# A change to a kernel

A Trainium2 kernel in Tile. Each change is traced through the code before it is run; then its result is given, and at the end why.

## The inputs

From the reference program:

~~~python
kernel_name = 'mk_gnn_ffn_d1_gnn_r8_61dbb5'
~~~

The reference program's inputs, by name, type and shape:

~~~text
x: float32 [1250, 512]
src: int32 [41250]
dst: int32 [41250]
L0_gnn_W1: float32 [128, 512]
L0_gnn_b1: float32 [128]
L0_gnn_W2: float32 [64, 128]
L0_gnn_b2: float32 [64]
L0_gnn_Wd1: float32 [128, 64]
L0_gnn_bd1: float32 [128]
L0_gnn_Wd2: float32 [256, 128]
L0_gnn_bd2: float32 [256]
L0_gnn_Wd3: float32 [512, 256]
L0_gnn_bd3: float32 [512]
L0_ffn_expert_weights: float32 [512, 2]
L0_ffn_expert_indices: int32 [512, 2]
L0_ffn_w1: float32 [8, 512, 256]
L0_ffn_w2: float32 [8, 256, 512]
~~~

## The kernel

This version passes the check below. Parts that the changes do not touch are left out, as marked.

~~~python
from contextlib import ExitStack
import concourse.bass as bass
import concourse.tile as tile
from concourse import mybir
from concourse.masks import make_identity
from concourse._compat import with_exitstack
F32 = mybir.dt.float32
F16 = mybir.dt.float16
BF16 = mybir.dt.bfloat16
U16 = mybir.dt.uint16
I32 = mybir.dt.int32
AF = mybir.ActivationFunctionType
OP = mybir.AluOpType
P = 128
LN_EPS = 1e-5
def kernel_body(tc, *args):
    nc = tc.nc
    with tc.tile_pool(name="flag", bufs=1) as pool:
        flag = pool.tile([1, 1], I32, name="flag")
        earlier = sorted_path(tc, flag, *args)
        missed = nc.values_load(flag[0:1, 0:1], min_val=0, max_val=1)
        with tc.If(missed == 1):
            general_path(tc, earlier, *args)
GN = 6
SL = 256
WIN = 896
GB = 8
SG = 16
LATE = 2
TW = 16
CAP = 160
SHARED = ((0, 1, 2, 3), (4, 5, 6, 7))
LAYER = (4, 6, 8, 10, 12)
# ... lines 34 to 56 left out
):
    nc = tc.nc
    N, D = x.shape
    E = src.shape[0]
    HID = W1T.shape[1]
    LAT = W2T.shape[1]
    D1 = Wd1T.shape[1]
    D2 = Wd2T.shape[1]
    NT = (N + P - 1) // P
    KD = D // P
    K2 = D2 // P
    TOK, TOPK = ew.shape
    TT = TOK // P
    NE, _, FF = w1.shape
    KF = FF // P
    assert HID == P and D1 == P and D == 512 and TOK == 512 and 2 * LAT == P
    NG = (N + GN - 1) // GN
    LASTG = (NG - 1) // SG * SG
    CG = (NG + 1) // 2
    NK = GN * NT
    HT = SL // P
    assert HT == 2 and CG <= P and NT <= TW and GB * NK <= 512
    assert LATE * NT % 4 == 0 and NK % 4 == 0
    def rows(t):
        return min(P, N - t * P)
    NF = N // P
    chunks = [(c, min(512, N - c)) for c in range(0, N, 512)]
    WAHEAD = 3
    MORE = 2
    REST = CAP - P
    ST = NE + len(SHARED)
    share_of = {e: b for b, es in enumerate(SHARED) for e in es}
    assert TOPK == 2 and REST == 32 and KF * CAP <= 512
    assert sorted(share_of) == list(range(NE)) and all(len(es) * REST <= P for es in SHARED)
    ctx.enter_context(tc.manual_schedule())
    const = ctx.enter_context(tc.tile_pool(name="const", bufs=1))
    big = ctx.enter_context(tc.tile_pool(name="big", bufs=1))
    wring = ctx.enter_context(tc.tile_pool(name="wring", bufs=WAHEAD))
    work = ctx.enter_context(tc.tile_pool(name="work", bufs=2))
    dram = ctx.enter_context(tc.tile_pool(name="dram", bufs=1, space=bass.MemoryType.DRAM))
    held = ctx.enter_context(tc.tile_pool(name="held", bufs=len(chunks), space=bass.MemoryType.PSUM))
    graph_only = ctx.enter_context(ExitStack())
    graph = graph_only.enter_context(tc.tile_pool(name="graph", bufs=1))
    ohp = graph_only.enter_context(tc.tile_pool(name="ohp", bufs=3))
    accs = graph_only.enter_context(tc.tile_pool(name="accs", bufs=2, space=bass.MemoryType.PSUM))
    mixed = graph_only.enter_context(tc.tile_pool(name="mixed", bufs=3, space=bass.MemoryType.PSUM))
    def held_bank(name):
        return held.tile([P, 512], F32, tag="held", name=name)
    def bank(name):
        return mixed.tile([P, 512], F32, tag="mixed", name=name)
# ... lines 107 to 109 left out
    win = graph.tile([CG, 2, WIN], I32)
    rest = []
    for c in range(2):
        starts = [min(max(slope * (c * CG + p) - half, 0), last) for p in range(CG)]
        inner = [p for p in range(CG) if 0 < starts[p] < last]
        lo, hi = inner[0], inner[0] + len(inner) // 16 * 16
        cuts = sorted({0, lo, hi, inner[-1] + 1, CG})
        for a, b in zip(cuts[:-1], cuts[1:]):
# ... lines 118 to 127 left out
    for to, of in rest:
        nc.scalar.dma_start(out=to, in_=of)
    xs = big.tile([P, NT, D], F32)
    W1s = const.tile([P, KD, HID], F32)
    SOON = 5
    def load_x(t, q):
        return q.dma_start(out=xs[: rows(t), t, :], in_=x[t * P : t * P + rows(t)]).ins
    for t in range(SOON):
        load_x(t, nc.sync)
        if t == 0:
            nc.sync.dma_start(out=W1s, in_=W1T.rearrange("(k p) f -> p k f", p=P))
    ews = const.tile([P, TT, TOPK], F32)
    eis = const.tile([P, TT, TOPK], I32)
    nc.sync.dma_start(out=eis, in_=ei.rearrange("(t p) k -> p t k", p=P))
    nc.sync.dma_start(out=ews, in_=ew.rearrange("(t p) k -> p t k", p=P))
    gi = const.tile([CG, 2], F32)
# ... lines 144 to 146 left out
    iota_m = const.tile([P, P], F16)
# ... lines 148 to 150 left out
    iota_n = const.tile([P, GN, NT], F16)
# ... lines 152 to 159 left out
    ident = const.tile([P, P], F32)
    make_identity(nc, ident)
    node0 = const.tile([CG, 2], F32)
    nc.vector.tensor_scalar(node0, gi, float(GN), None, op0=OP.mult)
    first = const.tile([CG, 2], F32)
    nc.vector.tensor_scalar(first, gi, float(slope), float(half), op0=OP.mult, op1=OP.subtract)
    nc.vector.tensor_scalar(first, first, 0.0, float(last), op0=OP.max, op1=OP.min)
    lead = const.tile([CG, 2, 2], F32)
    nc.vector.tensor_scalar(lead[:, 0, :], gi, -float(GN), None, op0=OP.mult)
    nc.vector.tensor_scalar(lead[:, 1, :], gi, -float(GN * TW), None, op0=OP.mult)
    ones16 = const.tile([P, 1], F16)
    nc.vector.memset(ones16, 1.0)
    ones = const.tile([P, 1], F32)
    nc.vector.memset(ones, 1.0)
    eps = const.tile([P, 1], F32)
    nc.vector.memset(eps, LN_EPS)
    warm = const.tile([P, 1], F32)
    nc.scalar.activation(warm, eps, AF.Sqrt)
    ident16 = const.tile([P, P], F16)
    nc.vector.tensor_copy(ident16, ident)
    identb = const.tile([P, P], BF16)
    nc.vector.tensor_copy(identb, ident)
    mv = const.tile([P, NT, 2], F32)
    deg = const.tile([P, NT], F32)
    root = const.tile([P, NT], F32)
    dcol = const.tile([P, NT], F32)
    hs = graph.tile([P, NT, HID], F32)
    h2 = graph.tile([P, NT, LAT], F32)
    if NF < NT:
# ... lines 189 to 192 left out
        nc.vector.memset(deg[edge:, NF:], 0.0)
        nc.vector.memset(hs[edge:, NF, :], 0.0)
        nc.vector.memset(h2[edge:, NF, :], 0.0)
    lates = [graph.tile([P, SG, NK], F16, name=f"on1_{i}") for i in range(3)]
    for late in lates:
        nc.vector.memset(late, 0.0)
    iota_d = graph.tile([P, 2, HT * CG, GN], F16)
# ... lines 200 to 205 left out
    less = const.tile([CG, 2], F32)
    begin = const.tile([CG, 2], I32)
    sg = graph.tile([CG, 2, SL], I32)
    dg = graph.tile([CG, 2, SL], I32)
    gathers = []
    winh = win.bitcast(U16).rearrange("p c (w two) -> p c w two", two=2)
    for c in range(2):
        junk = graph.tile([CG, WIN], F16, tag="junk", name=f"junk{c}")
# ... lines 214 to 222 left out
        nc.vector.tensor_scalar(
# ... lines 224 to 227 left out
            op0=OP.add,
            op1=OP.min,
        )
        for a, to in ((dst, dg), (src, sg)):
# ... lines 232 to 239 left out
    for t in range(SOON, NT):
        ins = load_x(t, nc.sync)
        if t == SOON:
            tc.add_manual_dep(
# ... lines 244 to 248 left out
    PER = 512 // HID
    products = [held_bank(f"ph{j}") for j in range((NT + PER - 1) // PER)]
    def statistics(t):
        r = rows(t)
        st = work.tile([P, 6], F32, tag="st", name=f"st{t}")
        nc.vector.bn_stats(st[:r], xs[:r, t, :])
        nc.vector.bn_aggr(mv[:r, t, :], st[:r])
    xTs = {}
    centered = {}
    def center(t):
        r = rows(t)
        centered[t] = work.tile([P, D], F32, tag="xc", name=f"xc{t}")
        nc.scalar.activation(
            centered[t][:r], xs[:r, t, :], AF.Identity, bias=mv[:r, t, 0:1], scale=-1.0
        )
    def turned(t):
        r = rows(t)
        if t not in centered:
            center(t)
        xc = centered.pop(t)
        pt = bank(f"pt{t}").rearrange("p (k r) -> p k r", k=KD)
        for k in range(KD):
            nc.tensor.transpose(pt[:, k, :r], xc[:r, k * P : (k + 1) * P], ident[:r, :r])
        xTs[t] = work.tile([P, KD, P], F32, tag="xT", name=f"xT{t}")
        nc.scalar.copy(xTs[t][:, :, :r], pt[:, :, :r])
    def product(t):
        r = rows(t)
        xT = xTs.pop(t)
        to = products[t // PER][:r, (t % PER) * HID : (t % PER + 1) * HID]
        for k in range(KD):
            nc.tensor.matmul(to, xT[:, k, :r], W1s[:, k, :], start=(k == 0), stop=(k == KD - 1))
    keys_m = graph.tile([P, 2 * CG, HT, 4], F16)
    keys_n = graph.tile([P, 2 * CG, HT, 4], F16)
    keys_d = graph.tile([P, 2, HT * CG, 2], F16)
    def keys(c):
        def new(dt, name):
            return graph.tile([CG, SL], dt, tag=name, name=f"{name}{c}")
        key_d = new(F16, "key_d")
        nc.scalar.activation(key_d, dg[:, c, :], AF.Identity, bias=lead[:, 0, c : c + 1])
        scaled = new(F32, "scaled")
        nc.scalar.activation(
            scaled, dg[:, c, :], AF.Identity, bias=lead[:, 1, c : c + 1], scale=float(TW)
        )
        return key_d, scaled
    def more_keys(c, key_d, scaled):
        def new(dt, name):
            return graph.tile([CG, SL], dt, tag=name, name=f"{name}{c}")
        hi7 = new(I32, "hi7")
        nc.vector.tensor_single_scalar(hi7, sg[:, c, :], 7, op=OP.logical_shift_right)
        key_m = new(F16, "key_m")
        nc.vector.scalar_tensor_tensor(
            key_m, hi7, float(-P), sg[:, c, :], op0=OP.mult, op1=OP.add
        )
        key_n = new(F16, "key_n")
        nc.vector.tensor_tensor(key_n, scaled, hi7, op=OP.add)
        return key_m, key_n, key_d
    def turn_keys(c, key_m, key_n, key_d):
        for key, to, name, copy in (
            (key_m, keys_m, "m", nc.scalar.copy),
            (key_n, keys_n, "n", nc.scalar.copy if c else nc.vector.tensor_copy),
            (key_d, keys_d, "d", nc.scalar.copy),
        ):
            pk = bank(f"pk{name}{c}")
            for h in range(HT):
                nc.tensor.matmul(
                    pk[:, h * CG : (h + 1) * CG],
                    key[:, h * P : (h + 1) * P],
                    ident16[:CG, :CG],
                    start=True,
                    stop=True,
                )
            view = pk[:, : HT * CG]
            if name == "d":
                copy(to[:, c], view.unsqueeze(2).broadcast_to([P, HT * CG, 2]))
            else:
                view = view.rearrange("p (h g) -> p g h", h=HT)
                copy(to[:, c * CG : (c + 1) * CG], view.unsqueeze(3).broadcast_to([P, CG, HT, 4]))
    line = dram.tile([NT * P], F32, name="line")
    drow = big.tile([P, N], F32)
    rrow = win.rearrange("p c w -> p (c w)").bitcast(F32)[0:1, :N]
    ohd = graph.tile([P, HT, 2 * CG, GN], F16)
    def degree_rows(c):
        nc.vector.tensor_tensor(
            ohd[:, :, c * CG : (c + 1) * CG].rearrange("p h g (a f) -> p h g a f", f=2),
            iota_d[:, c].rearrange("p (h g) (a f) -> p h g a f", h=HT, f=2),
            keys_d[:, c]
            .rearrange("p (h g) f -> p h g f", h=HT)
            .unsqueeze(3)
            .broadcast_to([P, HT, CG, GN // 2, 2]),
            op=OP.is_equal,
        )
    nodes = ohd.rearrange("p h g i -> p h (g i)")
    def degree_sums():
        pd = bank("pd")
        for t in range(NT):
# ... lines 344 to 352 left out
        for r, ts in ((P, slice(0, NF)), (rows(NT - 1), slice(NF, NT))):
            nc.scalar.activation(root[:r, ts], pd[:r, ts], AF.Sqrt, bias=ones[:r])
        for r, ts in ((P, slice(0, NF)), (rows(NT - 1), slice(NF, NT))):
            nc.scalar.copy(deg[:r, ts], pd[:r, ts])
    def degree_row():
        for c, w in chunks:
            pr = bank(f"pr{c}")
            for h in range(HT):
                nc.tensor.matmul(
                    pr[0:1, :w], ones16, nodes[:, h, c : c + w], start=(h == 0), stop=(h == HT - 1)
                )
            nc.scalar.activation(rrow[:, c : c + w], pr[0:1, :w], AF.Sqrt, bias=ones[0:1])
    def degree_inverse():
        nc.vector.reciprocal(dcol, root)
        nc.vector.tensor_mul(dcol2, dcol, dcol)
        nc.sync.dma_start(out=line.rearrange("(t p) -> p t", p=P), in_=dcol)
        nc.sync.dma_start(
            out=drow, in_=bass.AP(tensor=line.tensor, offset=line.offset, ap=[[0, P], [1, N]])
        )
    cuts = []
    slot = [0]
    def cut(h, parts, name, later=0):
        r, n = h.shape[0], h.free_size()
        low = work.tile([P, 512], F32, tag="low32", name=f"low{name}")[:r, :n]
        low = low.rearrange("p (a b) -> p a b", b=h.shape[2])
        nc.scalar.copy(parts[0], h)
        def middle():
            nc.vector.tensor_sub(low, h, parts[0])
            nc.scalar.copy(parts[1], low)
            cuts.append((slot[0], lambda: nc.vector.tensor_sub(parts[2], low, parts[1])))
        cuts.append((slot[0] + later, middle))
    def cut_on():
        ready = [c for c in cuts if c[0] < slot[0]][:2]
        for c in ready:
            cuts.remove(c)
            c[1]()
        slot[0] += 1
    hp = [graph.tile([P, NT, HID], BF16, name=f"hp{i}") for i in range(3)]
    scale = const.tile([P, NT], F32)
    dcol2 = const.tile([P, NT], F32)
    sd = const.tile([P, NT], F32)
    def deviations(a, b):
        nc.scalar.activation(sd[:, a:b], mv[:, a:b, 1], AF.Sqrt, bias=eps)
    def scales(a, b):
        nc.vector.reciprocal(scale[:, a:b], sd[:, a:b])
        nc.vector.scalar_tensor_tensor(
            scale[:, a:b], scale[:, a:b], -1.0, dcol[:, a:b], op0=OP.mult, op1=OP.mult
        )
    def scaled_parts(j):
        ts = range(j * PER, min(NT, (j + 1) * PER))
        for t in ts:
            r = rows(t)
            nc.scalar.mul(
                hs[:r, t, :],
                products[j][:r, (t - ts[0]) * HID : (t - ts[0] + 1) * HID],
                scale[:r, t : t + 1],
            )
        s = slice(ts[0], ts[-1] + 1)
        cut(hs[:, s, :], [q[:, s, :] for q in hp], f"h{j}", 1)
    T = big.tile([P, NT, NG * GN], BF16)
    supers = [(g, min(SG, NG - g)) for g in range(0, NG, SG)]
    def onehot(to, iota, key):
        n = iota.shape[1]
        j = key.shape[1]
        nc.vector.tensor_tensor(
            to.rearrange("p j (a f) -> p j a f", f=4),
            iota.rearrange("p (a f) -> p a f", f=4).unsqueeze(1).broadcast_to([P, j, n // 4, 4]),
            key.unsqueeze(2).broadcast_to([P, j, n // 4, 4]),
            op=OP.is_equal,
        )
    def source_rows(g0, ng):
        om = ohp.tile([P, SG * HT, P], F16, tag="om", name=f"om{g0}")
        km = keys_m.rearrange("p g h f -> p (g h) f")
        onehot(om[:, : ng * HT], iota_m, km[:, g0 * HT : (g0 + ng) * HT])
        return om
    def target_rows(g0, ng):
        on0 = ohp.tile([P, SG, NK], F16, tag="on0", name=f"on0_{g0}")
        onehot(on0[:, :ng], iota_n, keys_n[:, g0 : g0 + ng, 0, :])
        on1 = lates[g0 // SG % len(lates)]
        n0 = LATE * NT if g0 < LASTG else 0
        onehot(on1[:, :ng, n0:], iota_n[:, n0:], keys_n[:, g0 : g0 + ng, 1, :])
        return on0, on1
    def count(g0, ng, oh, at):
        om, on0, on1 = oh
        acc = accs.tile([P, 512], F32, tag="acc", name=f"acc{g0}")
# ... lines 438 to 452 left out
        )
    pieces = []
    def fill(n):
        for _ in range(min(n, len(pieces))):
            pieces.pop(0)()
    h1T = graph.tile([P, N], F32)
    h2hm = big.tile([P, NT, 2 * LAT], BF16)
    h2lo = big.tile([P, NT, LAT], BF16)
    def spread(ps, c, w, t, stationaries, start, stop, row0=0):
        r = rows(t)
        lo, hi = max(c, t * P), min(c + w, t * P + r)
        whole = [(s, m, T[:r, t, c : c + w], 0, w) for s, m in stationaries]
        loops = []
# ... lines 466 to 469 left out
        for i, (s, m, moving, a, b) in enumerate(order):
            nc.tensor.matmul(
# ... lines 472 to 474 left out
                start=start and i == 0,
                stop=stop and i == len(order) - 1,
            )
    def first_layer(c, w):
        box = {}
        def part(t):
            if t == 0:
                box["ps"] = bank(f"l1_{c}")
                nc.tensor.matmul(
                    box["ps"][:, :w], b1r, rrow[:, c : c + w], start=True, stop=False
                )
            spread(box["ps"], c, w, t, [(q, HID) for q in hp], False, t == NT - 1)
        def finish():
            nc.scalar.activation(h1T[:, c : c + w], box["ps"][:, :w], AF.Relu)
        def second():
# ... lines 490 to 501 left out
            s = slice(ts[0], ts[-1] + 1)
            cut(h2[:, s, :], [h2hm[:, s, :LAT], h2hm[:, s, LAT:], h2lo[:, s, :]], f"g{c}")
        pieces.extend([lambda t=t: part(t) for t in range(NT)])
        pieces.append(finish)
        pieces.append(second)
    sums = {}
    def second_parts(c, w, ts, thick):
        def part(t):
            if t == 0 and thick:
                sums[c] = held_bank(f"l2_{c}")
            pair = (h2hm, 2 * LAT) if thick else (h2lo, LAT)
            row0 = 0 if thick else t % 2 * LAT
            spread(sums[c], c, w, t, [pair], t == 0 and thick, t == NT - 1 and thick, row0)
        return [lambda t=t: part(t) for t in ts]
    Wd2s = const.tile([P, D2], F32)
    Wd3s = const.tile([P, K2, D], F32)
    bd3s = const.tile([P, D], F32)
    first_w, second_w = {}, {}
    def ring_of(e):
        return wring if e % (WAHEAD + MORE) < WAHEAD else wpost
    def load_first(e):
        if e < NE:
            first_w[e] = ring_of(e).tile([P, KD, FF], F32, tag="w1", name=f"w1_{e}")
            nc.sync.dma_start(out=first_w[e], in_=w1[e].rearrange("(k p) f -> p k f", p=P))
    def load_second(e):
        if e < NE:
            second_w[e] = ring_of(e).tile([P, KF, D], F32, tag="w2", name=f"w2_{e}")
            nc.sync.dma_start(out=second_w[e], in_=w2[e].rearrange("(k p) f -> p k f", p=P))
    def load_expert(e):
        load_first(e)
        load_second(e)
    statistics(0)
    center(0)
    statistics(1)
    center(1)
    first_keys = keys(0)
    turned(0)
    turned(1)
    statistics(2)
    first_keys = more_keys(0, *first_keys)
    turn_keys(0, *first_keys)
    late_keys = keys(1)
    center(2)
    product(0)
    product(1)
    made = {0: (source_rows(*supers[0]),)}
    statistics(3)
    turned(2)
    made[0] = (*made[0], *target_rows(*supers[0]))
    center(3)
    product(2)
    turned(3)
    late_keys = more_keys(1, *late_keys)
    statistics(4)
    W2s = const.tile([P, LAT], F32)
    nc.sync.dma_start(out=W2s, in_=W2T)
    Wd1s = const.tile([P, D1], F32)
    for k in range(2):
        nc.sync.dma_start(out=Wd1s[k * LAT : (k + 1) * LAT, :], in_=Wd1T)
    def column(a, n, name):
        t = const.tile([n, 1], F32, name=name)
        nc.sync.dma_start(out=t, in_=a.rearrange("(p o) -> p o", o=1))
        return t
    b1r = const.tile([1, HID], F32)
# ... lines 566 to 568 left out
    bd2s = [column(bd2[k * P : (k + 1) * P], P, f"bd2s{k}") for k in range(K2)]
    nc.sync.dma_start(out=Wd2s, in_=Wd2T)
    nc.sync.dma_start(out=Wd3s, in_=Wd3T.rearrange("(k p) f -> p k f", p=P))
    nc.sync.dma_start(
        out=bd3s, in_=bass.AP(tensor=bd3.tensor, offset=bd3.offset, ap=[[0, P], [1, D]])
    )
    def weights():
        for e in range(WAHEAD):
            load_expert(e)
    bias1 = const.tile([P, 1], F32)
    def latent_bias():
        pb = bank("pb")
        nc.tensor.matmul(pb[:, 0:1], Wd1s[:LAT], b2s, start=True, stop=True)
        nc.scalar.activation(bias1, pb[:, 0:1], AF.Identity, bias=bd1s)
    steps = "f1 s0 f2 s1 f3 s2 s3 s8 f4 f5 s4 f6 s5 f7 s6 s9 s7"
    BL = TT * TOPK
    LC = 6
    oh = const.tile([P, BL, NE], F16)
    upto = const.tile([P, BL + 1, NE], F16)
    tri = const.tile([P, P], F16)
    every = const.tile([P, P], F16)
    ids = const.tile([P, BL], F32)
    info = const.tile([P, BL, LC], BF16)
    ranks = const.tile([P, BL, NE], F32)
    refused = const.tile([P, BL + TT], F32)
    at_row = graph.tile([P, BL, P], BF16)
    parts = const.tile([P, BL, LC, ST], BF16)
    lists = const.tile([P, LC, ST], F32)
    row = const.tile([P, 1], F32)
    aside = const.tile([P, ST], F32)
    tokens = const.tile([P, ST], I32)
    targets = const.tile([P, ST], I32)
    wslot = const.tile([P, ST], F32)
    pool = nc.gpsimd
    def router_pairs():
        pool.memset(tri, 1.0)
        pool.affine_select(
# ... lines 606 to 608 left out
            compare_op=OP.is_gt,
            fill=0.0,
            base=0,
            channel_multiplier=-1,
# ... lines 613 to 625 left out
        e = const.tile([P, TT, TOPK], F32, name="e")
        diff = const.tile([P, TT], F32, name="diff")
        share = const.tile([P, TT, TOPK], F32, name="share")
        a = const.tile([P, TT], F32, name="wa")
        b = const.tile([P, TT], F32, name="wb")
# ... lines 631 to 636 left out
        def chosen(to, w, op):
            pool.tensor_single_scalar(to, diff, 0.0, op=op)
            pool.tensor_mul(to, to, w)
# ... lines 640 to 643 left out
        total = const.tile([P, TT], F32, name="total")
        twice = const.tile([P, TOPK, TT], F32, name="twice")
# ... lines 646 to 650 left out
        for k in range(TOPK):
            pool.tensor_mul(a, twice[:, k, :], total)
            pool.tensor_add(share[:, :, k], share[:, :, k], a)
            pool.tensor_single_scalar(a, twice[:, 1 - k, :], -float(2 * NE), op=OP.mult)
            pool.tensor_add(pair[:, :, k], pair[:, :, k], a)
        for b in range(BL):
# ... lines 657 to 660 left out
        for i, step in enumerate((1, 2, 4)):
            to = upto[:, 1:] if step == 4 else const.tile([P, BL, NE], F16, name=f"run{i}")
# ... lines 663 to 665 left out
        base = const.tile([P, BL], F32, name="base")
# ... lines 667 to 684 left out
        for i in range(2, 5):
            pool.tensor_copy(info[:, :, i], left)
            if i < 4:
                pool.tensor_sub(left, left, info[:, :, i])
    def router_ranks():
        pr = bank("pr")[:, : BL * NE]
        nc.tensor.matmul(
            pr, every, upto[:, :BL].rearrange("p b e -> p (b e)"), start=True, stop=False
        )
        nc.tensor.matmul(pr, tri, oh.rearrange("p b e -> p (b e)"), start=False, stop=True)
        nc.scalar.copy(ranks, pr.rearrange("p (b e) -> p b e", e=NE))
    def router_places():
# ... lines 697 to 702 left out
        def new(name):
            return const.tile([P, BL], F32, name=name)
        beyond, batch, chunk, at = new("beyond"), new("batch"), new("chunk"), new("at")
        pool.tensor_single_scalar(beyond, rank, float(P), op=OP.is_ge)
        pool.tensor_single_scalar(chunk, ids, -1.0, op=OP.mult)
        pool.tensor_scalar(at, ids, float(REST), -float(P), op0=OP.mult, op1=OP.add)
        for b in range(1, len(SHARED)):
            e0 = SHARED[b][0]
            pool.tensor_single_scalar(batch, ids, float(e0), op=OP.is_ge)
            pool.tensor_add(chunk, chunk, batch)
            pool.tensor_single_scalar(
                batch, batch, float(REST * (SHARED[b - 1][0] - e0)), op=OP.mult
            )
            pool.tensor_add(at, at, batch)
# ... lines 717 to 725 left out
        none = new("none")
        pool.tensor_single_scalar(none, refused[:, :BL], float(ST), op=OP.mult)
        pool.tensor_add(chunk, chunk, none)
        pool.tensor_single_scalar(none[:, :TT], refused[:, BL:], float(2 * ST), op=OP.mult)
        pool.tensor_add(chunks_of[:, :, 1], chunks_of[:, :, 1], none[:, :TT])
        in_chunk = const.tile([P, BL, ST], BF16, name="in_chunk")
# ... lines 732 to 738 left out
        pool.tensor_tensor(
            parts,
            in_chunk.unsqueeze(2).broadcast_to([P, BL, LC, ST]),
            info.unsqueeze(3).broadcast_to([P, BL, LC, ST]),
            op=OP.mult,
        )
    def router_lists():
        pl = bank("pl")
        for b in range(BL):
            nc.tensor.matmul(
                pl[:, : LC * ST],
                at_row[:, b, :],
                parts[:, b].rearrange("p c j -> p (c j)"),
                start=(b == 0),
                stop=(b == BL - 1),
            )
        nc.scalar.copy(lists, pl[:, : LC * ST].rearrange("p (c j) -> p c j", j=ST))
    def router_tokens():
        token, other = lists[:, 0], lists[:, 1]
        pool.tensor_add(token, token, other)
        pool.tensor_single_scalar(tokens, token, float(TOK), op=OP.add)
        pool.tensor_single_scalar(other, token, 0.0, op=OP.is_equal)
        pool.tensor_mul(other, other, aside)
        pool.tensor_add(token, token, lists[:, 5])
        pool.tensor_add(token, token, other)
        pool.tensor_single_scalar(targets, token, float(TOK), op=OP.add)
        pool.tensor_add(wslot, lists[:, 4], lists[:, 3])
        pool.tensor_add(wslot, wslot, lists[:, 2])
    results_d = dram.tile([TOPK * TOK + ST * P, D], F32, name="results_d")
    def clear_results():
        zero = graph.tile([P, D], F32, name="zero")
        nc.vector.memset(zero, 0.0)
        nc.sync.dma_start(
            out=results_d[: TOPK * TOK].rearrange("(t p) d -> p t d", p=P),
            in_=zero.unsqueeze(1).broadcast_to([P, TOPK * TT, D]),
        )
    def both(f, *ts):
        return [lambda t=t: f(t) for t in ts]
    SPLIT = PER * (NT // PER)
    plan = {
        (0, 0): both(product, 3) + [lambda: turn_keys(1, *late_keys)],
        (0, 2): both(statistics, 5),
        (0, 1): both(turned, 4, 5),
        (0, 3): both(statistics, 6) + both(degree_rows, 0, 1),
        (1, 0): both(product, 4) + [degree_sums] + both(turned, 6),
        (1, 2): both(statistics, 7),
        (1, 1): [lambda: deviations(0, SPLIT)] + both(product, 5) + both(turned, 7),
        (1, 3): both(statistics, 8) + [degree_inverse, lambda: scales(0, SPLIT), weights],
        (2, 0): both(product, 6) + both(turned, 8) + both(scaled_parts, 0),
        (2, 2): both(statistics, 9),
        (2, 1): [lambda: deviations(SPLIT, NT)] + both(product, 7) + both(turned, 9),
        (2, 3): [lambda: scales(SPLIT, NT)],
        (3, 0): both(product, 8) + both(scaled_parts, 1),
        (3, 1): both(product, 9) + both(scaled_parts, 2) + [degree_row],
    }
    router_pairs()
    plan[(2, 0)] = plan[(2, 0)] + [router_ranks, router_places]
    plan[(5, 1)] = [latent_bias]
    plan[(5, 3)] = [clear_results]
    plan[(11, 1)] = [router_lists, router_tokens]
    done = 0
    for k, (g0, ng) in enumerate(supers):
        om, on0, on1 = made.pop(k)
        for at in range(0, SG, GB):
            if k + 1 < len(supers):
                if at == 0:
                    ahead = (source_rows(*supers[k + 1]),)
                else:
                    made[k + 1] = (*ahead, *target_rows(*supers[k + 1]))
            if at < ng:
                count(g0 + at, min(GB, ng - at), (om, on0, on1), at)
            for step in plan.get((k, at // GB), ()):
                step()
            cut_on()
            if k >= LAYER[0]:
                fill(3)
            for step in plan.get((k, 2 + at // GB), ()):
                step()
        ready = min(N, (g0 + ng) * GN)
        if k + 1 in LAYER:
            first_layer(done, ready - done)
            done = ready
    c0, c1, c2 = chunks
    def add_last_bias(t):
        r = rows(t)
        nc.vector.tensor_add(xs[:r, t, :], xs[:r, t, :], bd3s[:r])
    for t in range(TT):
        add_last_bias(t)
    begun = done // P
    half = TT + 2
    fill(len(pieces))
    first_layer(done, N - done)
    last = pieces.pop()
    def thick(c, ts):
        return second_parts(*c, ts, thick=True)
    def thin(c, ts):
        return second_parts(*c, ts, thick=False)
    pieces.extend(thick(c0, range(half)) + thin(c0, range(half)))
    pieces.append(last)
    pieces.extend(thick(c0, range(half, begun)) + thin(c0, range(half, begun)))
    pieces.extend(thick(c1, range(begun)))
    while pieces:
        fill(1)
        cut_on()
    while cuts:
        cut_on()
    pieces.extend(thin(c0, range(begun, NT)) + thick(c0, range(begun, NT)))
    fill(len(pieces))
    graph_only.close()
    XG = 5
    YB = 4
    post = ctx.enter_context(tc.tile_pool(name="post", bufs=1, reuse_waits="tile"))
    rings = ctx.enter_context(tc.tile_pool(name="rings", bufs=XG, reuse_waits="tile"))
    ybufs = ctx.enter_context(tc.tile_pool(name="ybufs", bufs=YB, reuse_waits="tile"))
    wpost = ctx.enter_context(tc.tile_pool(name="wpost", bufs=MORE, reuse_waits="tile"))
    psum = ctx.enter_context(
        tc.tile_pool(name="psum", bufs=5, space=bass.MemoryType.PSUM, reuse_waits="tile")
    )
    def bank(name):
        return psum.tile([P, 512], F32, tag="ps", name=name)
    z, y1, y2 = {}, {}, {}
    def latent(c, w):
        z[c] = work.tile([P, 512], F32, tag="z", name=f"z{c}")
        nc.vector.tensor_mul(z[c][:, :w], sums[c][:, :w], drow[:, c : c + w])
    def decode1(c, w):
        p1 = bank(f"pd1_{c}")
        nc.tensor.matmul(p1[:, :w], Wd1s, z[c][:, :w], start=True, stop=True)
        y1[c] = work.tile([P, 512], F32, tag="y1", name=f"y1_{c}")
        nc.scalar.activation(y1[c][:, :w], p1[:, :w], AF.Relu, bias=bias1)
    def decode2(c, w):
        y2[c] = post.tile([P, K2, 512], F32, tag=f"y2_{c}", name=f"y2_{c}")
        for k in range(K2):
            p2 = bank(f"pd2_{c}_{k}")
            nc.tensor.matmul(
                p2[:, :w], Wd2s[:, k * P : (k + 1) * P], y1[c][:, :w], start=True, stop=True
            )
            nc.scalar.activation(y2[c][:, k, :w], p2[:, :w], AF.Relu, bias=bd2s[k])
    def decode3(c, t):
        r = rows(t)
        p3 = bank(f"pd3_{t}")
        for k in range(K2):
            nc.tensor.matmul(
                p3[:r],
                y2[c][:, k, t * P - c : t * P - c + r],
                Wd3s[:, k, :],
                start=(k == 0),
                stop=(k == K2 - 1),
            )
        nc.vector.tensor_add(xs[:r, t, :], p3[:r], xs[:r, t, :])
        if t >= TT:
            q = nc.sync if t < AHEAD else nc.scalar
            q.dma_start(out=out[t * P : t * P + r, :], in_=xs[:r, t, :])
    x2 = post.tile([P, TT, D], F32)
    mv2 = post.tile([P, TT, 2], F32)
    sd2 = post.tile([P, TT], F32)
    rs2 = post.tile([P, TT], F32)
    x2d = dram.tile([TOK + 1, D], F32, name="x2d")
    zeros = post.tile([1, D], F32)
    pool.memset(zeros, 0.0)
    nc.sync.dma_start(out=x2d[TOK : TOK + 1, :], in_=zeros)
    xg = {}
    def second_stats(t):
        st = work.tile([P, 6], F32, tag="st", name=f"st2_{t}")
        nc.vector.bn_stats(st, xs[:, t, :])
        nc.vector.bn_aggr(mv2[:, t, :], st)
        nc.scalar.activation(sd2[:, t : t + 1], mv2[:, t, 1:2], AF.Sqrt, bias=eps)
    def second_norm(t):
        nc.vector.reciprocal(rs2[:, t : t + 1], sd2[:, t : t + 1])
        nc.vector.tensor_scalar(
            x2[:, t, :],
            xs[:, t, :],
            mv2[:, t, 0:1],
            rs2[:, t : t + 1],
            op0=OP.subtract,
            op1=OP.mult,
        )
        nc.sync.dma_start(out=x2d[t * P : (t + 1) * P, :], in_=x2[:, t, :])
    def fetch(j):
        xg[j] = rings.tile([P, D], F32, tag="xg", name=f"xg{j}")
        pool.indirect_dma_start(
            out=xg[j],
            out_offset=None,
            in_=x2d[:],
            in_offset=bass.IndirectOffsetOnAxis(ap=tokens[:, j : j + 1], axis=0),
        )
    xgT = post.tile([P, KD, NE, CAP], F32)
    turns = [0]
    def second_turn(j):
        pt = bank(f"qt{j}").rearrange("p (k r) -> p k r", k=KD)
        for k in range(KD):
            nc.tensor.transpose(pt[:, k, :], xg[j][:, k * P : (k + 1) * P], ident)
        if j < NE:
            to = xgT[:, :, j, :P]
        else:
            es = SHARED[j - NE]
            to = xgT[:, :, es[0] : es[0] + len(es), P:]
            pt = pt[:, :, : len(es) * REST].rearrange("p k (e r) -> p k e r", r=REST)
        (nc.scalar.copy if turns[0] % 2 else nc.vector.tensor_copy)(to, pt)
        turns[0] += 1
    hT = {}
    def hidden(e):
        hT[e] = post.tile([P, KF, CAP], F32, tag=f"hT{e % 5}", name=f"hT{e}")
# ... lines 941 to 951 left out
    def results(j):
        es = (j,) if j < NE else SHARED[j - NE]
        py = bank(f"ey{j}")
# ... lines 955 to 960 left out
        y = ybufs.tile([P, D], F32, tag="y", name=f"y{j}")
        if len(scattered) % 2:
            nc.scalar.mul(y, py, wslot[:, j : j + 1])
        else:
            nc.vector.tensor_scalar(y, py, wslot[:, j : j + 1], None, op0=OP.mult)
        pool.memset(between, 0.0)
        ins = pool.indirect_dma_start(
# ... lines 968 to 976 left out
    between = post.tile([1, 1], F32)
    def add_results(k):
        got = post.tile([P, TT, D], F32, name="got") if k else x2
        for t in range(TT):
            row0 = (k * TT + t) * P
            ins = nc.sync.dma_start(out=got[:, t, :], in_=results_d[row0 : row0 + P]).ins
            for j, ins0 in scattered.items():
                if k == 0 and j == NE - 1:
                    tc.declare_no_dep(ins, ins0, reason="rows of lower experts only")
                else:
                    order(ins, ins0)
        return got
    def order(ins, ins0):
        tc.add_manual_dep(
            ins,
            ins0.name,
            mybir.DependencyInfo(mybir.DependencyClass.Sync, mybir.DependencyReason.DATA),
            reason="rows of results",
        )
    for e in range(WAHEAD, WAHEAD + MORE):
        load_expert(e)
    rest_of_c1 = thin(c1, range(NT)) + thick(c1, range(begun, NT))
    pieces.extend(rest_of_c1)
    pieces.extend(thick(c2, range(NT - 1)) + thin(c2, range(NT)) + thick(c2, range(NT - 1, NT)))
    latent(*c0)
    fill(4)
    decode1(*c0)
    fill(4)
    decode2(*c0)
    fill(4)
    gelu = const.tile([P, 1], F32, name="gelu")
    for t in range(TT):
        decode3(0, t)
        second_stats(t)
        if t:
            second_norm(t - 1)
    second_norm(TT - 1)
    queue = [j for b, es in enumerate(SHARED) for j in (es[0], NE + b, *es[1:])]
    fetched, made_up = list(queue), list(queue)
    for _ in range(XG):
        fetch(fetched.pop(0))
    fill(len(rest_of_c1) - 12)
    latent(*c1)
    fill(len(pieces))
    decode1(*c1)
    latent(*c2)
    decode2(*c1)
    decode1(*c2)
    for t in range(TT, NT):
        add_last_bias(t)
    AHEAD = TT + 2
    decode3(c1[0], TT)
    decode2(*c2)
    nc.scalar.activation(gelu, eps, AF.Gelu)
    for t in range(TT + 1, AHEAD):
        decode3(c1[0], t)
    def turn_next(e):
        need = {e, NE + share_of[e]}
        while need & set(made_up):
            j = made_up.pop(0)
            second_turn(j)
            if fetched:
                fetch(fetched.pop(0))
    turn_next(0)
    covered = const.tile([P, 1], F32, name="covered")
    over = const.tile([P, 1], F32, name="over")
# ... lines 1043 to 1050 left out
    def first(e):
        if e + 1 < NE:
            turn_next(e + 1)
        if e:
            hidden(e)
            load_first(e + WAHEAD + MORE)
    load_first(WAHEAD + MORE)
    for step in steps.split():
        what, j = step[0], int(step[1:])
        if what == "f":
            first(j)
        elif what == "s":
            results(j)
            if j == NE:
                for e in range(WAHEAD + MORE, NE):
                    load_second(e)
    assert steps.endswith(f"s{NE - 1}")
    got = [add_results(k) for k in range(TOPK)]
    for t in range(AHEAD, NT):
        decode3(c1[0] if t < 2 * TT else c2[0], t)
    for t in range(TT):
        nc.vector.tensor_add(xs[:, t, :], xs[:, t, :], got[0][:, t, :])
    for t in range(TT):
        nc.vector.tensor_add(xs[:, t, :], xs[:, t, :], got[1][:, t, :])
        nc.sync.dma_start(out=out[t * P : (t + 1) * P, :], in_=xs[:, t, :])
    return []
@with_exitstack
# ... lines 1078 to 1099 left out
):
    nc = tc.nc
    def store(out, in_):
        ins = nc.sync.dma_start(out=out, in_=in_).ins
        for ins0 in earlier:
            tc.add_manual_dep(
                ins,
                ins0.name,
                mybir.DependencyInfo(mybir.DependencyClass.Sync, mybir.DependencyReason.DATA),
                reason="rows of the output",
            )
    N, D = x.shape
    E = src.shape[0]
    HID = W1T.shape[1]
    LAT = W2T.shape[1]
    D1 = Wd1T.shape[1]
    D2 = Wd2T.shape[1]
    NT = (N + P - 1) // P
    NPAD = NT * P
    KD = D // P
    K2 = D2 // P
    TOK, TOPK = ew.shape
    TT = TOK // P
    NE, _, FF = w1.shape
    KF = FF // P
    assert HID == P and D1 == P and D == 512 and TOK == 512
    def rows(t):
        return min(P, N - t * P)
    chunks = [(c, min(512, N - c)) for c in range(0, N, 512)]
    NB = 3
    WB = (N + NB - 1) // NB
    blocks = [(b * WB, min(WB, N - b * WB)) for b in range(NB)]
    WAHEAD = 3
    const = ctx.enter_context(tc.tile_pool(name="gconst", bufs=1))
    big = ctx.enter_context(tc.tile_pool(name="gbig", bufs=1))
    wring = ctx.enter_context(tc.tile_pool(name="gwring", bufs=WAHEAD))
    ohp = ctx.enter_context(tc.tile_pool(name="gohp", bufs=2))
    work = ctx.enter_context(tc.tile_pool(name="gwork", bufs=2))
    psum = ctx.enter_context(tc.tile_pool(name="gpsum", bufs=8, space=bass.MemoryType.PSUM))
    def bank(name):
        return psum.tile([P, 512], F32, tag="ps", name=name)
    EC = (E + P - 1) // P
# ... lines 1142 to 1144 left out
    edges_i = const.tile([P, 2, EC], I32)
# ... lines 1146 to 1158 left out
    iota = const.tile([P, NPAD], F16)
# ... lines 1160 to 1162 left out
    ident = const.tile([P, P], F32)
    make_identity(nc, ident)
    ones = const.tile([P, P], F32)
    nc.vector.memset(ones, 1.0)
    eps = const.tile([P, 1], F32)
    nc.vector.memset(eps, LN_EPS)
    edges = const.tile([P, 2, EC], F32)
    nc.vector.tensor_copy(edges, edges_i)
    xs = big.tile([P, NT, D], F32)
    NF = N // P
    nc.sync.dma_start(out=xs[:, :NF, :], in_=x[: NF * P].rearrange("(t p) d -> p t d", p=P))
    if NF < NT:
        nc.sync.dma_start(out=xs[: rows(NF), NF, :], in_=x[NF * P :])
    W1s = const.tile([P, KD, HID], F32)
    nc.scalar.dma_start(out=W1s, in_=W1T.rearrange("(k p) f -> p k f", p=P))
    W2s = const.tile([P, LAT], F32)
    nc.scalar.dma_start(out=W2s, in_=W2T)
    Wd1s = const.tile([LAT, D1], F32)
    nc.scalar.dma_start(out=Wd1s, in_=Wd1T)
    Wd2s = const.tile([P, D2], F32)
    nc.scalar.dma_start(out=Wd2s, in_=Wd2T)
    Wd3s = const.tile([P, K2, D], F32)
    nc.scalar.dma_start(out=Wd3s, in_=Wd3T.rearrange("(k p) f -> p k f", p=P))
    def column(a, n, name):
        t = const.tile([n, 1], F32, name=name)
        nc.scalar.dma_start(out=t, in_=a.rearrange("(p o) -> p o", o=1))
        return t
# ... lines 1190 to 1193 left out
    bd3s = const.tile([P, D], F32)
    nc.scalar.dma_start(
        out=bd3s, in_=bass.AP(tensor=bd3.tensor, offset=bd3.offset, ap=[[0, P], [1, D]])
    )
    ews = const.tile([P, TT, TOPK], F32)
    nc.scalar.dma_start(out=ews, in_=ew.rearrange("(t p) k -> p t k", p=P))
    eis = const.tile([P, TT, TOPK], I32)
    nc.scalar.dma_start(out=eis, in_=ei.rearrange("(t p) k -> p t k", p=P))
    expert_w = {}
    def load_expert(e):
        if e < NE:
            a = wring.tile([P, KD, FF], F32, tag="w1", name=f"w1_{e}")
            nc.sync.dma_start(out=a, in_=w1[e].rearrange("(k p) f -> p k f", p=P))
            b = wring.tile([P, KF, D], F32, tag="w2", name=f"w2_{e}")
            nc.sync.dma_start(out=b, in_=w2[e].rearrange("(k p) f -> p k f", p=P))
            expert_w[e] = (a, b)
    for e in range(WAHEAD):
        load_expert(e)
    def normalised(t, r, name):
        st = work.tile([P, 6], F32, tag="st", name=f"{name}st{t}")
        nc.vector.bn_stats(st[:r], xs[:r, t, :])
        mv = work.tile([P, 2], F32, tag="mv", name=f"{name}mv{t}")
        nc.vector.bn_aggr(mv[:r], st[:r])
        sd = work.tile([P, 1], F32, tag="sd", name=f"{name}sd{t}")
        nc.scalar.activation(sd[:r], mv[:r, 1:2], AF.Sqrt, bias=eps[:r])
        rs = work.tile([P, 1], F32, tag="rs", name=f"{name}rs{t}")
        nc.vector.reciprocal(rs[:r], sd[:r])
        xn = work.tile([P, D], F32, tag="xn", name=f"{name}xn{t}")
        nc.vector.tensor_scalar(
            xn[:r], xs[:r, t, :], mv[:r, 0:1], rs[:r], op0=OP.subtract, op1=OP.mult
        )
        return xn
    def transposed(xn, r, to, name):
        pt = bank(name).rearrange("p (k r) -> p k r", k=KD)
        for k in range(KD):
            nc.tensor.transpose(pt[:, k, :r], xn[:r, k * P : (k + 1) * P], ident[:r, :r])
        nc.scalar.copy(to, pt[:, :, :r])
    hs = big.tile([P, NT, HID], F32)
    def first_product(t):
        r = rows(t)
        xn = normalised(t, r, "a")
        xT = work.tile([P, KD, P], F32, tag="xT", name=f"xT{t}")
        transposed(xn, r, xT[:, :, :r], f"pt{t}")
        ph = bank(f"ph{t}")
        for k in range(KD):
            nc.tensor.matmul(
                ph[:r, :HID], xT[:, k, :r], W1s[:, k, :], start=(k == 0), stop=(k == KD - 1)
            )
        nc.scalar.copy(hs[:r, t, :], ph[:r, :HID])
        nc.gpsimd.tensor_add(xs[:r, t, :], xs[:r, t, :], bd3s[:r])
    for t in range(NT):
        first_product(t)
    T = big.tile([P, NT, N], F32)
    nc.vector.memset(T, 0.0)
    with tc.For_i(0, EC, 1) as j:
        ohs = ohp.tile([P, NPAD], F16, name="ohs")
        nc.vector.tensor_scalar(ohs, iota, edges[:, 0, bass.ds(j, 1)], None, op0=OP.is_equal)
        ohd = ohp.tile([P, NPAD], F16, name="ohd")
# ... lines 1252 to 1259 left out
    degp = big.tile([P, NPAD], F32)
# ... lines 1261 to 1269 left out
    def inverse_root(to, ps, name):
        n = to.shape[1]
        sq = work.tile([P, 512], F32, tag="sq", name=name)
        nc.scalar.activation(sq[:, :n], ps[:, :n], AF.Sqrt)
        nc.vector.reciprocal(to, sq[:, :n])
    dcol = const.tile([P, NT], F32)
# ... lines 1276 to 1281 left out
    drow = big.tile([P, N], F32)
# ... lines 1283 to 1286 left out
    def spread(h, m, c, w, name):
        ps = bank(name)
        for t in range(NT):
            r = rows(t)
            nc.tensor.matmul(
                ps[:m, :w], h[:r, t, :m], T[:r, t, c : c + w], start=(t == 0), stop=(t == NT - 1)
            )
        u = work.tile([P, 512], F32, tag="u", name=f"u{name}")
        nc.vector.tensor_mul(u[:m, :w], ps[:m, :w], drow[:m, c : c + w])
        return u
    for t in range(NT):
        r = rows(t)
        nc.vector.tensor_scalar(hs[:r, t, :], hs[:r, t, :], dcol[:r, t : t + 1], None, op0=OP.mult)
    h1T = big.tile([P, N], F32)
    h2 = big.tile([P, NT, LAT], F32)
    for c, w in chunks:
        u = spread(hs, HID, c, w, f"l1_{c}")
        nc.scalar.activation(h1T[:, c : c + w], u[:, :w], AF.Relu, bias=b1s)
        for t in range(c // P, (c + w + P - 1) // P):
            r = rows(t)
# ... lines 1307 to 1310 left out
            nc.vector.tensor_scalar(
                h2[:r, t, :], p2[:r, :LAT], dcol[:r, t : t + 1], None, op0=OP.mult
            )
    eif = const.tile([P, TT * TOPK], F32)
    nc.vector.tensor_copy(eif, eis.rearrange("p t k -> p (t k)"))
    cw = const.tile([P, NE, TT], F32)
    for e in range(NE):
        m = work.tile([P, TT, TOPK], F32, tag="cm", name=f"cm{e}")
        nc.vector.scalar_tensor_tensor(
# ... lines 1320 to 1323 left out
            op0=OP.is_equal,
            op1=OP.mult,
        )
        nc.vector.tensor_reduce(cw[:, e, :], m, mybir.AxisListType.X, OP.add)
    def decode(c, w):
        u = spread(h2, LAT, c, w, f"l2_{c}")
        zT = work.tile([LAT, 512], F32, tag="zT", name=f"zT{c}")
        nc.scalar.activation(zT[:, :w], u[:LAT, :w], AF.Identity, bias=b2s)
        p1 = bank(f"pd1_{c}")
        nc.tensor.matmul(p1[:, :w], Wd1s, zT[:, :w], start=True, stop=True)
        y1 = work.tile([P, 512], F32, tag="y1", name=f"y1_{c}")
        nc.scalar.activation(y1[:, :w], p1[:, :w], AF.Relu, bias=bd1s)
        y2 = work.tile([P, K2, 512], F32, tag="y2", name=f"y2_{c}")
        for k in range(K2):
# ... lines 1338 to 1340 left out
            )
            nc.scalar.activation(y2[:, k, :w], p2[:, :w], AF.Relu, bias=bd2s[k])
        for t in range(c // P, (c + w + P - 1) // P):
            r = rows(t)
            p3 = bank(f"pd3_{t}")
            for k in range(K2):
# ... lines 1347 to 1352 left out
                )
            nc.vector.tensor_add(xs[:r, t, :], p3[:r], xs[:r, t, :])
            if t >= TT:
                store(out[t * P : t * P + r, :], xs[:r, t, :])
    x2T = big.tile([P, KD, TOK], F32)
    def second_norm():
        for t in range(TT):
            xn = normalised(t, P, "b")
            transposed(xn, P, x2T[:, :, t * P : (t + 1) * P], f"qt{t}")
    def expert(e):
        hT = work.tile([P, KF, TOK], F32, tag="hT", name=f"hT{e}")
# ... lines 1364 to 1375 left out
    def combine(e, hT):
        for t in range(TT):
# ... lines 1378 to 1386 left out
            nc.vector.scalar_tensor_tensor(
                xs[:, t, :], py, cw[:, e, t : t + 1], xs[:, t, :], op0=OP.mult, op1=OP.add
            )
            if e == NE - 1:
                store(out[t * P : (t + 1) * P, :], xs[:, t, :])
    decode(*chunks[0])
    second_norm()
# ... lines 1394 to 1401 left out
_TRANSPOSED = {"L0_gnn_W1", "L0_gnn_W2", "L0_gnn_Wd1", "L0_gnn_Wd2", "L0_gnn_Wd3"}
_INS = [
# ... lines 1404 to 1408 left out
def kernel(**inputs):
# ... lines 1410 to 1416 left out
    for name in _INS:
# ... lines 1418 to 1420 left out
        args.append(
            nc.dram_tensor(f"in_{name}_dram", a.shape, _mybir.dt.from_np(a.dtype), kind="ExternalInput").ap()
        )
    shape = _np.shape(inputs["x"])
    args.append(nc.dram_tensor("out_dram", shape, _mybir.dt.float32, kind="ExternalOutput").ap())
# ... lines 1426 to 1430 left out
~~~

## The check

Each version is built for the chip and then run in the instruction-level simulator with its race detector on. The run must end, and the outputs must be finite and agree with the reference within bounds. A version can fail by a data race, a semaphore race, a deadlock, NaN or inf, wrong values, a read of memory that it has not written, or a refusal by the build. The simulator fills memory that was never written with NaN and refuses most reads of bytes that still belong to an earlier tile. Tile gives a tile its slot at its first write; tiles of one tag take their slots in the order in which the code first writes them, while other ready work may be reordered; a deadlock over slots is found when the kernel is built.

## Change 1, to the kernel above

~~~diff
--- before.py
+++ after.py
@@ -408,7 +408,7 @@
                 scale[:r, t : t + 1],
             )
         s = slice(ts[0], ts[-1] + 1)
-        cut(hs[:, s, :], [q[:, s, :] for q in hp], f"h{j}", 1)
+        cut(hs[:, s, :], [q[:, s, :] for q in hp], f"h{j}", j == 0)
     T = big.tile([P, NT, NG * GN], BF16)
     supers = [(g, min(SG, NG - g)) for g in range(0, NG, SG)]
     def onehot(to, iota, key):
@@ -580,7 +580,7 @@
         pb = bank("pb")
         nc.tensor.matmul(pb[:, 0:1], Wd1s[:LAT], b2s, start=True, stop=True)
         nc.scalar.activation(bias1, pb[:, 0:1], AF.Identity, bias=bd1s)
-    steps = "f1 s0 f2 s1 f3 s2 s3 s8 f4 f5 s4 f6 s5 f7 s6 s9 s7"
+    steps = "f1 s0 f2 s1 f3 s2 s3 s8 f4 f5 f6 f7 s9 s4 s5 s6 s7"
     BL = TT * TOPK
     LC = 6
     oh = const.tile([P, BL, NE], F16)
@@ -774,28 +774,37 @@
         )
     def both(f, *ts):
         return [lambda t=t: f(t) for t in ts]
-    SPLIT = PER * (NT // PER)
+    groups = [(a, min(NT, a + PER)) for a in range(0, NT, PER)]
     plan = {
-        (0, 0): both(product, 3) + [lambda: turn_keys(1, *late_keys)],
+        (0, 0): both(product, 3) + [lambda: turn_keys(1, *late_keys)] + both(center, 4),
         (0, 2): both(statistics, 5),
-        (0, 1): both(turned, 4, 5),
+        (0, 1): both(turned, 4) + both(center, 5),
         (0, 3): both(statistics, 6) + both(degree_rows, 0, 1),
-        (1, 0): both(product, 4) + [degree_sums] + both(turned, 6),
+        (1, 0): both(turned, 5)
+        + both(product, 4)
+        + [degree_sums, lambda: deviations(*groups[0])]
+        + both(center, 6),
         (1, 2): both(statistics, 7),
-        (1, 1): [lambda: deviations(0, SPLIT)] + both(product, 5) + both(turned, 7),
-        (1, 3): both(statistics, 8) + [degree_inverse, lambda: scales(0, SPLIT), weights],
-        (2, 0): both(product, 6) + both(turned, 8) + both(scaled_parts, 0),
+        (1, 1): both(turned, 6) + both(product, 5) + both(center, 7),
+        (1, 3): both(statistics, 8) + [degree_inverse, lambda: scales(*groups[0]), weights],
+        (2, 0): both(turned, 7)
+        + both(product, 6)
+        + both(scaled_parts, 0)
+        + [lambda: deviations(*groups[1])]
+        + both(center, 8),
         (2, 2): both(statistics, 9),
-        (2, 1): [lambda: deviations(SPLIT, NT)] + both(product, 7) + both(turned, 9),
-        (2, 3): [lambda: scales(SPLIT, NT)],
-        (3, 0): both(product, 8) + both(scaled_parts, 1),
-        (3, 1): both(product, 9) + both(scaled_parts, 2) + [degree_row],
+        (2, 1): both(turned, 8) + both(product, 7) + both(center, 9),
+        (2, 3): [lambda: scales(*groups[1])],
+        (3, 0): both(turned, 9) + both(product, 8) + [router_ranks, router_places],
+        (3, 1): both(product, 9)
+        + both(scaled_parts, 1)
+        + [lambda: deviations(*groups[2]), degree_row],
+        (4, 2): [lambda: scales(*groups[2])],
+        (4, 1): both(scaled_parts, 2),
     }
     router_pairs()
-    plan[(2, 0)] = plan[(2, 0)] + [router_ranks, router_places]
     plan[(5, 1)] = [latent_bias]
     plan[(5, 3)] = [clear_results]
-    plan[(11, 1)] = [router_lists, router_tokens]
     done = 0
     for k, (g0, ng) in enumerate(supers):
         om, on0, on1 = made.pop(k)
@@ -821,8 +830,8 @@
     c0, c1, c2 = chunks
     def add_last_bias(t):
         r = rows(t)
-        nc.vector.tensor_add(xs[:r, t, :], xs[:r, t, :], bd3s[:r])
-    for t in range(TT):
+        pool.tensor_add(xs[:r, t, :], xs[:r, t, :], bd3s[:r])
+    for t in range(NT):
         add_last_bias(t)
     begun = done // P
     half = TT + 2
@@ -838,8 +847,11 @@
     pieces.extend(thick(c0, range(half, begun)) + thin(c0, range(half, begun)))
     pieces.extend(thick(c1, range(begun)))
     while pieces:
+        if len(pieces) == begun:
+            router_lists()
         fill(1)
         cut_on()
+    router_tokens()
     while cuts:
         cut_on()
     pieces.extend(thin(c0, range(begun, NT)) + thick(c0, range(begun, NT)))
@@ -892,6 +904,7 @@
     mv2 = post.tile([P, TT, 2], F32)
     sd2 = post.tile([P, TT], F32)
     rs2 = post.tile([P, TT], F32)
+    shift2 = post.tile([P, TT], F32)
     x2d = dram.tile([TOK + 1, D], F32, name="x2d")
     zeros = post.tile([1, D], F32)
     pool.memset(zeros, 0.0)
@@ -904,13 +917,20 @@
         nc.scalar.activation(sd2[:, t : t + 1], mv2[:, t, 1:2], AF.Sqrt, bias=eps)
     def second_norm(t):
         nc.vector.reciprocal(rs2[:, t : t + 1], sd2[:, t : t + 1])
-        nc.vector.tensor_scalar(
+        nc.vector.scalar_tensor_tensor(
+            shift2[:, t : t + 1],
+            mv2[:, t, 0:1],
+            -1.0,
+            rs2[:, t : t + 1],
+            op0=OP.mult,
+            op1=OP.mult,
+        )
+        nc.scalar.activation(
             x2[:, t, :],
             xs[:, t, :],
-            mv2[:, t, 0:1],
-            rs2[:, t : t + 1],
-            op0=OP.subtract,
-            op1=OP.mult,
+            AF.Identity,
+            bias=shift2[:, t : t + 1],
+            scale=rs2[:, t : t + 1],
         )
         nc.sync.dma_start(out=x2d[t * P : (t + 1) * P, :], in_=x2[:, t, :])
     def fetch(j):
@@ -1003,7 +1023,8 @@
     decode1(*c0)
     fill(4)
     decode2(*c0)
-    fill(4)
+    fill(len(rest_of_c1) - 8)
+    latent(*c1)
     gelu = const.tile([P, 1], F32, name="gelu")
     for t in range(TT):
         decode3(0, t)
@@ -1015,15 +1036,11 @@
     fetched, made_up = list(queue), list(queue)
     for _ in range(XG):
         fetch(fetched.pop(0))
-    fill(len(rest_of_c1) - 12)
-    latent(*c1)
+    decode1(*c1)
     fill(len(pieces))
-    decode1(*c1)
     latent(*c2)
     decode2(*c1)
     decode1(*c2)
-    for t in range(TT, NT):
-        add_last_bias(t)
     AHEAD = TT + 2
     decode3(c1[0], TT)
     decode2(*c2)
~~~

### Trace

1. The hunks, in order.
 - `cut(..., j == 0)`: the delay of the bf16 splits of `hs` into `hp`.
 - `steps`: expert order; tags `hT0..4`, weight rings, `ybufs`.
 - `plan`: `center`, `turned`, `product`, `deviations`, `scales`, `scaled_parts` and router steps move; tags `xc`, `xT`, `mixed`, tiles `sd`, `scale`, `hs`, `hp`.
 - `add_last_bias`: VectorE to GpSimd, now for all tiles of `xs`.
 - `router_lists` and `router_tokens` move into and after the drain loop.
 - `shift2` is new; `second_norm` moves to ScalarE.
 - `fill` counts and `latent`/`decode1` order in the tail.

2. Sizes. The plan names tiles 0 to 9, and `groups[2]` must exist. `len(chunks)` is 3 by `c0, c1, c2 = chunks`, and `GB * NK <= 512` gives 48·NT ≤ 512, so NT ≤ 10. With statistics issued for 0..9, NT = 10. PER = 512/128 = 4, so groups are (0,4), (4,8), (8,10), and the old SPLIT was 8.

3. The step order within one k is (k,0), `cut_on`, `fill`, (k,2), then (k,1), `cut_on`, `fill`, (k,3). Let n = 2k + at/8 number the `cut_on` calls. No printed call precedes the loop, so `slot[0]` is n when call n starts.

4. Do `xc` and `xT` (two slots each) hold? `center(4)` comes after `turned(3)`, and `center(5)` in (0,1) after `turned(4)` and `statistics(5)` in (0,2). In (1,0) `turned(5)` writes `xT5` while `xT4` is live; `xT3` was read by `product(3)` in (0,0). In (1,1) `turned(6)` takes the slot of `xT4`, read by `product(4)`. In (3,0) `turned(9)` takes the slot of `xT7`, read by `product(7)` in (2,1). At most two are live, so there is no cycle here.

5. Do the statistics and scales precede their readers? `deviations(0,4)` in (1,0) reads `mv` 0..3. `deviations(4,8)` in (2,0) follows `statistics(7)` in (1,2). `deviations(8,10)` in (3,1) follows `statistics(9)` in (2,2). `degree_inverse` writes `dcol` in (1,3) before each `scales`. `scales(8,10)` in (4,2) precedes `scaled_parts(2)` in (4,1), because (k,2) runs before (k,1). This closes.

6. When is `hp` complete? `cut` writes `parts[0]` at once. `middle` writes `parts[1]` and appends the closure that writes `parts[2]`. An entry runs only if `c[0] < slot[0]`.
 - Group 0: (2,0), slot 4, later 1, entry (5, middle). It runs at n=6 and appends 6; the last part runs at n=7.
 - Group 1: (3,1), slot 7, later 0, entry (7, middle). It is refused at n=7 (7 < 7 is false), runs at n=8 and appends 8; the last part runs at n=9.
 - Group 2: (4,1), slot 9, later 0, entry (9, middle). It is refused at n=9, runs at n=10 and appends 10; the last part runs at n=11.

7. When is `hp` read? `LAYER[0]` is 4, so `first_layer` is queued at the end of k=3. It extends `pieces` with `part(0)` to `part(9)`, then `finish`, then `second`. From k=4, `fill(3)` follows each `cut_on`.
 - n=8: parts 0, 1, 2, group 0, complete at n=7.
 - n=9: parts 3, 4, 5. Tiles 4 and 5 need group 1; its last part runs in the `cut_on` of n=9, just before the fill. Good.
 - n=10: parts 6, 7, 8. Tile 8 is in group 2. `hp[0]` was written at (4,1) and `hp[1]` in the `cut_on` of n=10, but `hp[2][:, 8:10, :]` is written only at n=11.
 So does `part(8)` read `hp[2]` at tile 8 before any write? It calls `spread(..., [(q, HID) for q in hp], False, ...)`, and all three parts are stationaries.

8. Check of that count against the passing code. There group 1 is cut at (3,0), slot 6, entry 7: middle at n=8, last part at n=9. Group 2 is cut at (3,1), slot 7, entry 8: `[:2]` admits both (8, middle2) and (8, final1) at n=9, and final2 runs at n=10, before parts 6 to 8. The old schedule meets the deadline exactly; the new one is one slot late.

9. Could something else write or postpone? `hp` is a graph tile written only through `cut`; no memset of it is printed. `spread` is partly left out, but its printed `whole` pairs each stationary with `T[:r, t, c : c + w]` for the given t, and `for i, (s, m, moving, a, b) in enumerate(order)` issues the matmuls. The automatic dependency cannot help: the write of `parts[2]` is created after the matmul, so it becomes a write after a read and waits for the reader. The order is enforced, and in the wrong direction, so this is not an unordered race. The matmul meets bytes of `hp[2]` that nothing wrote, filled with NaN. `part(9)` at n=11 comes after final2.

10. The remaining places, briefly.
 - Router: `router_ranks` and `router_places` move to (3,0). `router_lists` runs when `len(pieces) == begun`; the loop drops one piece at a time from a larger count, so it fires once and before `graph_only.close()`, while `at_row` lives. `router_tokens` follows, before any `fetch`.
 - `pool.tensor_add` uses only `xs` and `bd3s`, both SBUF; the Trainium skill bars GpSimd from PSUM only. All ten tiles get the bias before any `decode3`.
 - `shift2` is -mean·rs, written on VectorE before the ScalarE read; scale and bias as [P,1] pointers are legal for ACTIVATE by the Trainium skill. The value equals (x - mean)·rs.
 - Fills: 4 + 4 + len(rest_of_c1) - 8 is the whole of `rest_of_c1`, so `sums` of c1 is complete at `latent(*c1)`. `z` of c2 takes the slot of c0's `z`, already read.
 - `steps`: `hT5`, `hT6`, `hT7` reuse tags 0, 1, 2 after s0, s1, s2 and s8, their readers. s9 comes after f7, so experts 4..7 exist. `s7` is still last, so the assert holds.

11. Weighing. The only fault found is step 7, and it is certain on every schedule: group 2's third part is written one `cut_on` after `part(8)` reads it. It would show as a read of never-written bytes of `hp[2]`. The same NaN would travel through PSUM into `h1T`, so E is the nearest other label, but the unwritten read comes first. The forecast is a failure by that read.

Verdict before the run: it reads memory that it has not written, or goes out of bounds (chance of passing: 4 in 100).

### Result

The version read memory that it had not written, or went out of bounds.

~~~text
RuntimeError: Attempt to read data for sbuf tensor hp2_201 (id: 48) accessed memory that's uninitialized
~~~

## Trying a fix

Steps 6 and 7 found this fault: `hp2_201` is `hp[2]`, and `part(8)`, filled at n=10, reads tile 8 before the third part of group 2, due at n=11. The repair cuts group 2 one slot earlier, with its scales before it, and leaves the cut delays alone.

~~~diff
--- before.py
+++ after.py
@@ -800,6 +800,6 @@
         + both(scaled_parts, 1)
         + [lambda: deviations(*groups[2]), degree_row],
-        (4, 2): [lambda: scales(*groups[2])],
-        (4, 1): both(scaled_parts, 2),
+        (3, 3): [lambda: scales(*groups[2])],
+        (4, 0): both(scaled_parts, 2),
     }
     router_pairs()
~~~

The entry of group 2 becomes (8, middle): refused at n=8, run at n=9 beside the last part of group 1, with the third part at n=10 before parts 6 to 8. `deviations(*groups[2])` and `product(9)` in (3,1) precede both moved steps. The two `low32` tiles live at n=9 fit the two slots. What remains is a second fault in the moved router, the tail or left-out lines; the trace's step 10 found none there. Chance of passing: 88 in 100.

The patched version passed the check.

The patch cures the fault: group 2's third part is now issued at n=10, before `part(8)`. The passing run confirms that order in the simulator; the patched version was not run on a chip. The other hunks passed together, none proven alone. It gives up the later place of `scales(*groups[2])` and `scaled_parts(2)`. By the same count, passing `1 - j` in the `cut` call would also put group 2's `middle` at n=9; that version was not run.

## Why change 1 failed

The rule is that dependencies follow the order in which the code issues the accesses, so a write issued after its reader cannot feed it. It comes from how Tile records each access as it is traced. Before the change, the plan issued the last split of every group ahead of the first fill that used it.

A chip would meet the same fault (not run): the matmul would multiply whatever bytes lay in SBUF.

The trace in hindsight. The forecast was right. Steps 6 and 7 decided it, and they hold. The message names the tensor but not the tile within it, so that tile 8 is the place rests on the count. The left-out lines of `spread` stay unseen, but the result agrees with step 9. The failure did not settle step 10 on the router, the bias, `shift2` and the fills; the patched version keeps those changes and passed.

To carry over. When a staged producer is moved in a slot-driven plan, recount the slot in which its last deferred write is issued, and compare it with the slot in which the first consumer of each tile is issued.
